# A change to a kernel

A Trainium2 kernel in raw Bass. Each change is traced through the code before it is run; then its result is given, and at the end why.

## The inputs

From the reference program:

~~~python
kernel_name = 'mk_flamingo_gated_d2_seqx_r2_f53e9f'
~~~

The reference program's inputs, by name, type and shape:

~~~text
x: float32 [8, 512, 512]
ctx_1024: float32 [8, 120, 512]
mask_BxS2_ik0: int32 [8, 120]
g_xattn: float32 [2]
g_ffn: float32 [2]
L0_xattn_W_q: float32 [512, 512]
L0_xattn_W_k: float32 [512, 512]
L0_xattn_W_v: float32 [512, 512]
L0_xattn_W_o: float32 [512, 512]
L0_ffn_Wc: float32 [512, 32, 4]
L0_ffn_bc: float32 [32, 4]
L0_ffn_W1: float32 [32, 4, 512, 32]
L0_ffn_b1: float32 [32, 4, 32]
L0_ffn_W2: float32 [32, 4, 512, 32]
L0_ffn_b2: float32 [32, 4, 512]
L1_xattn_Wq: float32 [512, 512]
L1_xattn_bq: float32 [512]
L1_xattn_Wk: float32 [512, 512]
L1_xattn_bk: float32 [512]
L1_xattn_Wv: float32 [512, 512]
L1_xattn_bv: float32 [512]
L1_xattn_Wo: float32 [512, 512]
L1_xattn_bo: float32 [512]
L1_ffn_W_r: float32 [512, 512]
L1_ffn_W_k: float32 [512, 512]
L1_ffn_W_v: float32 [512, 512]
L1_ffn_mu_r: float32 [512]
L1_ffn_mu_k: float32 [512]
~~~

## The kernel

This version passes the check below. Parts that the changes do not touch are left out, as marked.

~~~python
from collections import namedtuple
from contextlib import ExitStack
import concourse.bass as bass
import numpy as np
from concourse import mybir
ALU = mybir.AluOpType
ACT = mybir.ActivationFunctionType
AX = mybir.AxisListType
F32 = mybir.dt.float32
F32R = mybir.dt.float32r
I32 = mybir.dt.int32
P = 128
B, T, D = 8, 512, 512
S2 = 120
H, DK = 16, 32
C = D // P
NT = T // P
HJ = P // DK
ES, EF, G = 128, 32, 32
NG = B * T // G
GB = T // G
GT = P // G
NTILE = B * NT
EJ = P // EF
EK = ES // EJ
EPS = 1e-5
SCALE = 1.0 / float(np.sqrt(np.float32(DK)))
BIG = 1e30
RG = 2
RING = 8
def f(ap):
    return ap.bitcast(F32)
# ... lines 33 to 45 stand in the diff
FFN_ROOMS = [("a1_wqh", (0, 16 * KB), "f_wh0 f_wl0"), ("a1_pr", (0, 16 * KB), "f_wh1 f_wl1"),
             ("a1_rp", (0, 32 * KB), "f_x4"), ("a1_xn", (0, 8 * KB), "f_mix"), ("a1_permb", (0, 8 * KB), "f_xn"),
             ("a1_x", (2 * X_SPAN, 8 * KB), "f_dif"), ("a1_x", (X_SPAN, 8 * KB), "f_xmkh"),
             ("a1_xth", (-32, 16 * KB + 32), "f_xt f_xmkl"), ("a1_qh", (0, 8 * KB), "f_xmrh"),
             ("a1_ql", (0, 8 * KB), "f_xmrl"), ("a1_bc", (0, 16 * KB), "f_wh2 f_wl2"),
             ("a1_woh", (0, 16 * KB), "f_kh f_kl"), ("a1_ath", (0, 8 * KB), "f_th"), ("a1_atl", (0, 8 * KB), "f_ka f_kk"),
             ("a1_pvs", (0, 4 * KB), "f_tmp"), ("e_b1", (0, 400), "f_mu f_gate f_stats f_mv f_mark f_ve f_rstd")]
HALF = B // 2
Engines = namedtuple("Engines", "sync gpsimd scalar vector tensor")
# ... lines 55 to 61 stand in the diff
Behind = namedtuple("Behind", "load act dve pe")
Front = namedtuple("Front", "cleared half_written written groups_read spare_banks banks")
Prepared = namedtuple("Prepared", "load_x load_weight load_constants high_parts low_parts tanh_gate power first_token "
                                  "mixes_low transposed mixes_high norm_first mixes_first transposes banks_back")
class Place:
    def __init__(self, nc, start, end):
        self.nc, self.here, self.end, self.at = nc, start, end, {}
    def __call__(self, name, shape, dt=F32):
        at = -(-self.here // 32) * 32
        self.here = at + 4 * int(np.prod(shape[1:]))
        assert self.here <= self.end, (name, self.here - self.end)
        self.at[name] = at
        return self.nc.alloc_sbuf_tensor_at(name, shape, dt, offset=at)
    def over(self, name, shape, other, dt=F32):
        return self.nc.alloc_sbuf_tensor_at(name, shape, dt, offset=self.at[other])
class Steps:
    def __init__(self, eng, sem, base=0):
        self.eng, self.sem, self.base, self.n = eng, sem, base, 0
# ... lines 80 to 82 left out
    def link(self, ins):
        self.count(ins)
        self.eng.wait_ge(self.sem, self.base + self.n)
# ... lines 86 to 108 left out
def keys_and_values(nc, sb, sem, bank, ctx_t, weights, biases, mask, mask_t, x, kh_d, kl_d, v_d, norms_d, following):
# ... lines 110 to 113 left out
    w_hl = [(sb(f"kv_wh{i}", [P, C, D], F32R), sb(f"kv_wl{i}", [P, C, D], F32R)) for i in range(3)]
    wh, wl = [a for a, _ in w_hl], [a for _, a in w_hl]
    raw = [sb.over(f"kv_raw{i}", [P, C, D], f"kv_wl{i}") for i in range(3)]
    ch, cl, craw = sb("kv_ch", [P, C, N], F32R), sb("kv_cl", [P, C, N], F32R), sb("kv_craw", [P, C, N])
    held, dropped = sb("kv_held", [P, N]), sb("kv_dropped", [P, N])
    fill = held
    kh, kl = sb("kv_kh", [P, NK, HALF], F32R), sb("kv_kl", [P, NK, HALF], F32R)
    vo = sb("kv_vo", [S2, NV, D + 1])
    bk, bv, bv_hl, low_row = sb("kv_bk", [P, C]), sb("kv_bv", [2, D]), sb("kv_bv_hl", [2, D], F32R), sb("kv_low_row", [2, 1])
    one, ones = sb("kv_one", [2, S2]), sb("kv_ones", [2, S2], F32R)
    mcol_i, vm = sb("kv_mcol_i", [S2, B], I32), sb("kv_vm", [S2, B])
    share, empty, mean = sb("kv_share", [P, B]), sb("kv_empty", [P, B]), sb("kv_mean", [P, C, B])
    stats, mv, mark = sb("kv_stats", [P, NT, 6]), sb("kv_mv", [P, NT, 2]), sb("kv_mark", [P, 1])
    ve, mhalf, norms = sb("kv_ve", [P, NT]), sb("kv_mhalf", [P, NT]), sb("kv_norms", [P, B, 2, NT])
    xb, mask_i = sb("kv_xb", [P, NX, NT, D]), sb("kv_mask_i", [P, N], I32)
# ... lines 129 to 145 left out
    def sync(sp):
# ... lines 147 to 153 left out
        def store_k(lay, u):
            n, m, half = 8 * lay + u, u // 2, u % 2
            rows, cols = slice(m * P, (m + 1) * P), slice(half * HALF, (half + 1) * HALF)
# ... lines 157 to 174 left out
        for n, (lay, kind, u) in enumerate(units):
# ... lines 176 to 199 left out
            if n == 23:
                for stored in norm_st[1:3]:
                    sp.wait_ge(stored, 16)
# ... lines 203 to 210 left out
    def gpsimd(pool):
        steps = Steps(pool, pchain)
        pool.memset(mhalf[:, :], -0.5)
        pool.memset(vo[:, :, D:D + 1], 1.0)
# ... lines 215 to 227 left out
    def scalar(act):
# ... lines 229 to 236 left out
        for n, (lay, kind, u) in enumerate(units):
# ... lines 238 to 242 left out
            if kind == "v" and lay:
# ... lines 244 to 246 left out
                act.activation(vo[:, k, D:D + 1], vm[:, u:u + 1], ACT.Copy)
                act.activation(vo[:, k, 0:D], bank[n % NB][0:S2, :], ACT.Copy, scale=vm[:, u:u + 1]).then_inc(v_done, 1)
            else:
                act.wait_ge(full[n % NB], n // NB + 1)
                if kind == "v":
# ... lines 252 to 254 left out
                    act.activation(vo[:, k, 0:D], bank[n % NB][0:S2, :], ACT.Copy).then_inc(v_done, 1)
# ... lines 256 to 268 left out
    def vector(dve):
# ... lines 270 to 274 left out
        def mask_tables():
# ... lines 276 to 278 left out
            steps.link(dve.tensor_reduce(share[:, :], held[:, :].rearrange("p (b s) -> p b s", s=S2), AX.X, ALU.add))
# ... lines 280 to 286 left out
        def norm(j):
# ... lines 288 to 300 left out
            dve.tensor_scalar(ve[:, :], mv[:, :, 1], EPS, None, ALU.add).then_inc(ve_done, 1)
        low_parts(wh[SLOT[0]], wl[SLOT[0]], raw[SLOT[0]], 0)
        low_parts(ch, cl, craw, C)
        for n, (lay, kind, u) in enumerate(units):
# ... lines 305 to 311 left out
            if kind == "k":
# ... lines 313 to 315 left out
                if lay:
                    dve.scalar_tensor_tensor(out=kl[:, k, :], in0=src[:, 0:HALF], scalar=bk[:, u // 2:u // 2 + 1],
                                             in1=f(kh[:, k, :]), op0=ALU.add, op1=ALU.subtract).then_inc(k_lo, 1)
                else:
                    dve.tensor_tensor(kl[:, k, :], src[:, 0:HALF], f(kh[:, k, :]), ALU.subtract).then_inc(k_lo, 1)
            if n == BIAS:
# ... lines 322 to 325 left out
                dve.scalar_tensor_tensor(out=bv_hl[:, :], in0=f(bv_hl[:, :]), scalar=low_row[:, 0:1], in1=bv[:, :],
                                         op0=ALU.mult, op1=ALU.add).then_inc(bv_done, 1)
# ... lines 328 to 331 left out
            if n in MEANS:
                for c in MEANS[n]:
                    ins = dve.tensor_reduce(mean[:, c], craw[:, c].rearrange("p (b s) -> p b s", s=S2), AX.X, ALU.add)
                steps.link(ins)
                of = slice(MEANS[n][0], MEANS[n][-1] + 1)
                steps.link(dve.tensor_tensor(mean[:, of], mean[:, of],
                                             share[:, :].unsqueeze(1).broadcast_to([P, len(MEANS[n]), B]), ALU.mult))
            if n in FILLS:
# ... lines 340 to 345 left out
                dve.tensor_tensor(craw[:, c], craw[:, c], fill[:, :], ALU.add).then_inc(filled, 1)
# ... lines 347 to 359 left out
    def tensor(pe):
        for n, (lay, kind, u) in enumerate(units):
# ... lines 362 to 368 left out
            if kind == "k":
                m, half = u // 2, u % 2
                cols = slice(half * HALF, (half + 1) * HALF)
# ... lines 372 to 380 left out
            else:
                cols = slice(u * S2, (u + 1) * S2)
# ... lines 383 to 393 left out
class Tiles:
    def __init__(self, nc, before, rooms):
        self.nc, self.rooms, self.places = nc, rooms, {}
        self.before = {name: at for place in before for name, at in place.at.items()}
    @property
    def at(self):
        return {name: at for place in self.places.values() for name, at in place.at.items()}
# ... lines 401 to 407 left out
    def over(self, name, shape, other, dt=F32):
        return self.nc.alloc_sbuf_tensor_at(name, shape, dt, offset=self.at[other])
class Uses:
    def __init__(self, before, turn, last, after=(), first=None):
        self.before, self.turn, self.last, self.after = before, turn, last, after
        self.first = turn if first is None else first
    def n(self, i, kind, k):
# ... lines 415 to 417 left out
        at = [x for x, name in enumerate(names) if name == kind][k]
        if i is None:
            return at
        at += len(self.before)
        if known and i == 0:
            return at
        if known and i == B:
            return at + len(self.first) + len(self.turn) * (B - 2) + len(self.last)
        return i * len(self.turn) + (at + len(self.first) - len(self.turn))
def attention(nc, lay, io, early, late, sem, eight, after, front=None, turned_place=None):
    route, merge = lay == 0, lay == 1
    if route:
        S = Uses(["score"], ["score"] * 3 + ["bc"] + ["max"] * C + ["score"], ["score"] * 3 + ["bc"])
# ... lines 431 to 436 left out
        S = Uses(["score"], ["score"] * 3 + ["ln1", "bc"] + ["max"] * C + ["score"],
                 ["score"] * 3 + ["bc"])
# ... lines 439 to 449 left out
    shapes = dict(
        wqh=([P, C, D], F32R), wql=([P, C, D], F32R), woh=([P, C, D], F32R), wol=([P, C, D], F32R),
        kl=([P, C, S2], F32R), mpick=([P, C, S2], F32R), kbd=([P, C, HJ * S2], F32R), vals=([S2, D + 1], F32),
# ... lines 453 to 457 left out
        xn=([P, NT, D], F32), x=([P, XS, NT, D] if route else [P, XS, X_SPAN // 4], F32), xr=([P, C, T], F32), mr=([P, 2 * T], F32), wch=([P, C, ES], F32R),
        wcl=([P, C, ES], F32R), bcol=([P, 1], F32), tie=([P, G], F32), lg=([P, T], F32), gmax=([P, GB], F32),
        perm=([P, T], F32), chosen=([P, NT, ES], F32), bq=([P, C], F32), bo=([P, D], F32), b2h=([ES, D], F32R), b2s=([ES, D], F32),
        b2l=([ES, D], F32R), rp=([ES, NT, GT, D], F32), permb=([ES, T], F32R), sums=([S2, H, DK], F32),
# ... lines 462 to 468 left out
    if route:
        allot(early, "wqh wql kl mpick kbd vals pick bc mx xr wch wcl bcol tie nstats nmv nmark nve nn mt " + small)
        allot(late, "qh ql xth xtl woh wol pr ath atl pvs rs rx lg gmax perm chosen xn x")
# ... lines 472 to 479 left out
    raw_q, raw_o = early.over(n_("raw_q"), [P, C, D], n_("wql")), late.over(n_("raw_o"), [P, C, D], n_("wol"))
    if merge:
        xs = xs[:, :, 0:NT * D].rearrange("p x (t d) -> p x t d", d=D)
    place_of = lambda j: j % XS if route else (j + 2) % XS
    if route:
# ... lines 485 to 487 left out
        raw_c = early.over(n_("raw_c"), [P, C, ES], n_("wcl"))
        sums = pick
    else:
        bq, bo, b2h, b2l, b2s, rp, permb, sums = (tile[n] for n in "bq bo b2h b2l b2s rp permb sums".split())
        b2 = early.over(n_("b2"), [ES, D], n_("b2l"))
    blank = xr[:, 0, :] if route else late.over(n_("blank"), [P, C * P], n_("bc"))[:, :]
    picks = blank[:, 0:C * S2].rearrange("p (c s) -> p c s", c=C)
    xn_0 = None if route else late.over(n_("xn_0"), [P, NT, D], n_("ql"))
# ... lines 496 to 498 left out
    x_in, x_st = sem(n_("x_in")), sem(n_("x_st"))
# ... lines 500 to 509 left out
    if route:
        xr_in, xn_st, perm_st, chosen_st = (sem(n_(s)) for s in ("xr_in", "xn_st", "perm_st", "chosen_st"))
# ... lines 512 to 522 left out
    prior = lambda i: None if first_turn(i) else i - 1
    ahead_by = lambda i, n: not isinstance(i, int) or i < B - n
    def turns(eng, turn, last=1, begin=2 if route else 1):
        for i in range(begin):
            turn(i)
        with eng.Fori(begin, B - last) as i:
# ... lines 529 to 534 left out
    def load_x(sp, j, sem_=x_in):
# ... lines 536 to 647 left out
    def low_parts(eng, i):
        hi, lo, raw = ((wqh, wql, raw_q), (woh, wol, raw_o))[i]
        for c in range(C):
            eng.wait_ge(w_hi[i], c + 1)
            eng.tensor_tensor(lo[:, c], raw[:, c], f(hi[:, c]), ALU.subtract).then_inc(w_lo[i], 1)
# ... lines 653 to 675 left out
    def turned(i, c):
        if i is not None:
            return f"s{c}", S.n(i, "ln1", 0)
        return FOUR[c][0], FOUR[c][1].n(None, "ln1", 0)
    def load_behind(sp, u):
# ... lines 681 to 696 left out
            sp.dma_start(bo[:, :], io["bo"].partition_broadcast(P)).then_inc(bo_in, 16)
        if u == 22:
            for k, uses in TW:
                sp.wait_ge(full[k], uses.n(None, "merge", 1) + 1)
            load_perm(sp, 1)
            for t in range(NT):
                load_experts(sp, 1, t)
        if u == 24:
            load_x(sp, 1)
# ... lines 706 to 715 stand in the diff
                load_x(sp, j, x_first[j])
        else:
            for q in range(4):
                front.written(sp, q)
            load_output_weight(sp)
            front.groups_read(sp, 3)
            sp.dma_start(b2s[:, :], io["b2"]).then_inc(b2_in, 16)
        def store_normed(i):
            sp.dma_start(tokens(io["xn_out"][i - 1]), xn[:, :, :]).then_inc(xn_st, 16)
        def store_perm(i):
            sp.wait_ge(permed, i)
            sp.dma_start(io["perm"][:, bass.ds((i - 1) * T, T)], perm[:, :]).then_inc(perm_st, 16)
# ... lines 728 to 730 left out
        def turn(i):
            last, tail = last_turn(i), route and not first_turn(i)
            ahead = not last and not (isinstance(i, int) and i == B - 2)
            if route and last:
                for k, uses in WV:
                    sp.wait_ge(full[k], uses.n(B - 2, "q", 1) + 1)
                sp.wait_ge(xn_st, 16 * (B - 2))
                sp.wait_ge(chosen_st, 16 * (B - 2))
                sp.wait_ge(x_st, 16 * (B - 3))
                after[0].load_ahead(sp, 0)
            if merge and last:
                for k, uses in WV:
                    sp.wait_ge(full[k], uses.n(B - 2, "q", 1) + 1)
                sp.wait_ge(x_st, 16 * (B - 2))
# ... lines 745 to 772 left out
            if route and ahead_by(i, XS - 1):
                if tail:
                    sp.wait_ge(x_st, 16 * i)
# ... lines 776 to 779 left out
            if merge and ahead:
                if not first_turn(i):
                    sp.wait_ge(x_st, 16 * i)
# ... lines 783 to 799 left out
            sp.dma_start(tokens(io["x_out"][i]), xs[:, place_of(i)]).then_inc(x_st, 16)
        sp.wait_ge(const, 4)
        turns(sp, turn, XS - 1 if route else 2, 2)
        if route:
# ... lines 804 to 806 left out
            sp.wait_ge(xn_st, 16 * B)
# ... lines 808 to 811 left out
            sp.wait_ge(perm_st, 16 * B)
        sp.wait_ge(x_st, 16 * B)
    def gpsimd(pool):
# ... lines 815 to 821 left out
        def add_bias(j):
            pool.wait_ge(normed, NT * (j + 1))
            for t in range(NT):
                pool.tensor_tensor(xs[:, place_of(j), t], xs[:, place_of(j), t], bo[:, :], ALU.add)\
                    .then_inc(bo_added, 1)
        def add_experts_bias(j, ts):
            if isinstance(j, int) and j == 2 and 0 in ts:
                pool.wait_ge(b2_in, 16)
            for t in ts:
                pool.wait_ge(rp_in[t], 16 * GT * (j + 1))
                for a in range(GT):
                    pool.tensor_tensor(rp[:, t, a], rp[:, t, a], b2s[:, :], ALU.add).then_inc(rp_biased, 1)
        def weigh_sums(i):
            pool.wait_ge(v_in, 16 * (i + 1))
            pool.tensor_tensor(sums[:, :, :].rearrange("s h r -> s (h r)"), pick[:, :, :].rearrange("s h r -> s (h r)"),
                               v[:, D:D + 1].broadcast_to([S2, H * DK]), ALU.mult).then_inc(sums_done, 1)
# ... lines 838 to 883 left out
    def scalar(act, step_of=None):
        def turned_high(i, cs):
            for c in cs:
                k, use = turned(i, c)
# ... lines 888 to 984 left out
                after[0].high_parts(act, 1)
                after[0].mixes_high(act, 0, 1)
                after[0].high_parts(act, 2)
        def behind(act, p):
            if p == 20:
                act.wait_ge(front.cleared, 1)
            if p == 22:
                act.wait_ge(w_in[2], 16)
# ... lines 993 to 999 stand in the diff
            if p in QUERIES_AT:
                queries(None, (QUERIES_AT.index(p),))
            if p == ROWS_AT:
                negated_max(None)
        if step_of is not None:
            return behind(act, step_of)
        turns(act, turn, 2 if route else 1)
        if route:
            every = range(4)
            after[0].evict_act(act, 0, 0, every)
            after[0].evict_act(act, 0, 1, every)
            second_norm(B, (0, 1))
            after[0].evict_act(act, 0, 2, every)
            second_norm(B, (2, 3))
            after[0].evict_act(act, 0, 3, every)
            after[0].evict_act(act, 0, 4, every)
# ... lines 1016 to 1022 stand in the diff
            steps.count(dve.memset(mark[:, t:t + 1], 0.0))
            return dve.bn_stats(stats[:, t, :], x[:, t, :])
        def variance(steps, count, ins):
            steps.link(ins)
            steps.count(dve.memset(mark[:, NT:NT + 1], 0.0))
            for t in range(NT):
                ins = dve.bn_aggr(mv[:, t, :], stats[:, t, :])
            steps.link(ins)
            if not (isinstance(count, int) and count == 0):
                dve.wait_ge(rstd_done, count)
            dve.tensor_scalar(ve[:, :], mv[:, :, 1], EPS, None, ALU.add).then_inc(ve_done, 1)
# ... lines 1034 to 1043 left out
        def later_variance(i):
# ... lines 1045 to 1053 left out
            dve.tensor_scalar(nve[:, :], nmv[:, :, 1], EPS, None, ALU.add).then_inc(nve_done, 1)
        NCHAIN = 4
        def apply(x, count, to=xn):
            if route and not (isinstance(count, int) and count == 0):
                dve.wait_ge(xn_st, 16 * count)
# ... lines 1059 to 1062 left out
        def merged(steps, i, j, t):
# ... lines 1064 to 1068 left out
            dve.scalar_tensor_tensor(out=xt, in0=bank[k][:, :], scalar=gate[:, 1:2], in1=xt,
                                     op0=ALU.mult, op1=ALU.add).then_inc(free[k], 1)
            dve.wait_ge(free[k], uses.n(i, "merge", t // 2) + 1)
            return statistics(steps, xs[:, place_of(j)], t)
        def turned_low(i, j, cs):
            for c in cs:
                k, _ = turned(i, c)
# ... lines 1076 to 1083 left out
        def queries(j, ms):
            for m in ms:
                k = WV[m % 2][0]
                dve.wait_ge(q_hi, C * j + m + 1)
                src, dst = bank[k][:, :], ql[:, m]
                if merge:
                    ins = dve.scalar_tensor_tensor(out=dst, in0=src, scalar=bq[:, m:m + 1], in1=f(qh[:, m]),
                                                   op0=ALU.add, op1=ALU.subtract)
                else:
                    ins = dve.tensor_tensor(dst, src, f(qh[:, m]), ALU.subtract)
                ins.then_inc(free[k], 1)
        def maxima(i, r, ts=range(NT)):
            for t in ts:
                k, use = max_bank(i, r, t)
                dve.wait_ge(full[k], use + 1)
                dve.tensor_reduce(mx[:, t, :, r], bank[k][:, 0:HJ * S2].rearrange("p (a s) -> p a s", a=HJ),
                                  AX.X, ALU.max).then_inc(free[k], 1)
        def begin(dve, n):
            if n == 22:
                steps = Steps(dve, dchain)
                dve.wait_ge(const, 1)
                steps.link(dve.tensor_reduce(part[:, :], ident[:, :].rearrange("p (a b) -> p b a", b=2)[:, 1, :], AX.X,
                                             ALU.add))
# ... lines 1107 to 1109 left out
            if n in MAXIMA_AFTER:
                maxima(None, *MAXIMA_AFTER[n])
# ... lines 1112 to 1115 left out
        def behind(dve, p):
            if p == 20:
                dve.wait_ge(front.cleared, 1)
            if p == 26:
                steps = Steps(dve, dchain)
                dve.wait_ge(const, 1)
                steps.link(dve.tensor_reduce(part[:, :], ident[:, :].rearrange("p (a b) -> p b a", b=2)[:, 1, :], AX.X,
                                             ALU.add))
# ... lines 1124 to 1127 left out
            if p == MERGE_AT:
                steps = Steps(dve, dchain, 2)
                for t in range(NT):
                    ins = merged(steps, None, 0, t)
                variance(steps, 0, ins)
                apply(xs[:, place_of(0)], 0, xn_0)
                low_parts(dve, 0)
            if p == NORM_AT:
                turned_low(None, 0, range(C))
# ... lines 1137 to 1143 stand in the diff
        if step_of is not None:
            return behind(dve, step_of)
        BEFORE = 2 if route else 2 + NT + 3
        def choose(steps, i):
            dve.wait_ge(full["t"], TB.n(i, "logits", 0) + 1)
            grouped = lambda a: a.rearrange("p (n t) -> p n t", t=G)
            dve.scalar_tensor_tensor(out=grouped(lg[:, :]), in0=grouped(bank["t"][:, :]),
                                     scalar=bcol[:, 0:1],
                                     in1=tie[:, :].unsqueeze(1).broadcast_to([P, GB, G]),
                                     op0=ALU.add, op1=ALU.add).then_inc(free["t"], 1)
            dve.wait_ge(free["t"], TB.n(i, "logits", 0) + 1)
            steps.link(dve.tensor_reduce(gmax[:, :], grouped(lg[:, :]), AX.X, ALU.max))
            if not (isinstance(i, int) and i == 1):
                dve.wait_ge(perm_st, 16 * (i - 1))
            dve.tensor_tensor(grouped(perm[:, :]), grouped(lg[:, :]),
                              gmax[:, :].unsqueeze(2).broadcast_to([P, GB, G]), ALU.is_equal)\
# ... lines 1160 to 1162 left out
        def turn(i):
# ... lines 1164 to 1186 left out
            else:
                dve.wait_ge(x_st, 16 * (B - 1))
# ... lines 1189 to 1194 left out
            dve.scalar_tensor_tensor(out=rx[:, :], in0=f(rx[:, :]), scalar=part[:, 0:1], in1=rs[:, :],
                                     op0=ALU.mult, op1=ALU.add).then_inc(free["m"], 1)
# ... lines 1197 to 1208 left out
            if not last:
                queries(j, (1, 2))
                maxima(i, 0)
                maxima(i, 1, (0, 1))
                queries(j, (3,))
                maxima(i, 1, (2, 3))
                maxima(i, 2)
            for t in range(NT):
# ... lines 1217 to 1226 left out
                dve.scalar_tensor_tensor(out=xt, in0=bank[k][:, :], scalar=gate[:, 0:1], in1=xt,
                                         op0=ALU.mult, op1=ALU.add).then_inc(free[k], 1)
# ... lines 1229 to 1231 left out
                if t == 0 and not last:
                    maxima(i, 3)
# ... lines 1234 to 1236 left out
                after[0].mixes_first(dve, 1)
                after[0].low_parts(dve, 2)
        dve.wait_ge(const, 4)
        turns(dve, turn, 3 if route else 1)
        if route:
            steps = Steps(dve, dchain, BEFORE + FIRST + TURN * (B - 1))
            apply(xs[:, place_of(B - 1)], B - 1)
            second_norm(B, range(C))
# ... lines 1245 to 1251 stand in the diff
            for c in cs:
                k, use = turned(i, c)
                pe.wait_ge(free[k], use)
                src = xn_0 if i is None else xn
                for t in range(NT):
                    last = pe.transpose(bank[k][:, t * P:(t + 1) * P], src[:, t, c * P:(c + 1) * P],
                                        ident[:, :])
                last.then_inc(full[k], 1)
# ... lines 1260 to 1268 left out
        def first_ready(i):
            def ready(c):
                if route:
                    pe.wait_ge(xt_lo, C * (0 if i is None else i + 1) + c + 1)
                else:
                    k, use = turned(i, c)
# ... lines 1275 to 1278 left out
        def queries(i, m):
            k, uses = WV[m % 2]
            pe.wait_ge(free[k], uses.n(i, "q", m // 2))
            cols = slice(m * P, (m + 1) * P)
# ... lines 1283 to 1301 left out
        def scores(i, j, g):
# ... lines 1303 to 1309 left out
            for n, rhs in enumerate((qh[:, g], ql[:, g], qh[:, g], mt[:, :])):
                if g == 0 and n == 3:
                    pe.wait_ge(free["t"], TB.n(i, "mt", 0) + 1)
                for b in range(HJ):
                    at = slice(b * DK, (b + 1) * DK)
                    lhs = kbd[at, g, b * S2:(b + 1) * S2] if n < 2 else (kl if n == 2 else mpick)[at, g, :]
                    ins = pe.matmul(bank[f"s{b}"][0:S2, :], lhs, rhs[at], start=(n == 0), stop=(n == 3))
                    if n == 3:
                        ins.then_inc(full[f"s{b}"], 1)
        def merge_tile(i, j, t):
# ... lines 1320 to 1323 left out
            out, cols = bank[k], slice(t * P, (t + 1) * P)
# ... lines 1325 to 1336 left out
        def behind(pe, p):
            if p == 20:
                pe.wait_ge(front.cleared, 1)
            if p == MERGE_AT:
                pe.wait_ge(e_lo, 1)
                front.spare_banks(pe)
                for t in range(NT):
                    merge_tile(None, 0, t)
            if p == NORM_AT:
                first_norm(None, range(C))
            if p in QUERIES_AT:
                m = QUERIES_AT.index(p)
                if m == 0:
# ... lines 1350 to 1359 stand in the diff
            if p == 2 * EK - 1:
                pe.wait_ge(const, 4)
                front.banks(pe)
                scores(None, 0, 0)
        def begin(pe, n):
            if n == 23:
                pe.wait_ge(w_lo[0], C)
            if n in MAXIMA_AFTER:
                if n == 24:
                    pe.wait_ge(kbd_in, 16 * HJ)
                r, ts = MAXIMA_AFTER[n]
                for t in ts:
# ... lines 1372 to 1385 left out
        def choices(i):
            pe.wait_ge(permed, i)
            pe.wait_ge(free["t"], TB.n(i, "chosen", 0))
            for t in range(NT):
                last = pe.transpose(bank["t"][:, t * ES:(t + 1) * ES], perm[:, t * P:(t + 1) * P], ident[:, :])
            last.then_inc(full["t"], 1)
        def turn(i):
# ... lines 1393 to 1415 left out
            def spread():
# ... lines 1417 to 1419 left out
                for g in range(C):
                    for q in range(C):
                        at = slice(q * DK, (q + 1) * DK)
                        ins = pe.matmul(bank[f"s{q}"][:, g * TQ:(g + 1) * TQ], bc[at, g, :], rx[at, :], start=True,
# ... lines 1424 to 1473 left out
            for t in range(NT):
                k, uses = WV[t % 2]
                pe.wait_ge(free[k], uses.n(i, "o", t // 2))
                out, cols = bank[k][:, :], slice(t * P, (t + 1) * P)
# ... lines 1478 to 1492 left out
        if route:
# ... lines 1494 to 1497 left out
            after[0].gather(pe, 0, 0)
            after[0].gather(pe, 0, 1)
            second_norm(B, (0, 1))
            after[0].gather(pe, 0, 2)
            second_norm(B, (2, 3))
            after[0].gather(pe, 0, 3)
            logits(B)
            after[0].gather(pe, 0, 4)
            choices(B)
            after[0].gather(pe, 0, 5)
            after[0].gather(pe, 0, 6)
            pe.wait_ge(free["t"], TB.n(B, "chosen", 0) + 1)
            after[0].gather(pe, 0, 7)
# ... lines 1511 to 1517 left out
    ahead = Ahead(load_weights, load_first, load_first_keys, load_second, load_output_weight, constants, first_norm, query_weights_high, query_weights_low,
                  first_norm_high, first_norm_low,
                  lambda act, n: scalar(act, n), lambda dve, n: vector(dve, n), lambda pe, n: tensor(pe, None, n))
    return Engines(sync, gpsimd, scalar, vector, tensor), ahead
def experts(nc, sb, sem, eight, io, behind):
    XQ = NTILE // 4
    WG, WE = EK // 4, 4 * EJ
    SETS, TS = NTILE // 4, 4
# ... lines 1526 to 1541 stand in the diff
    x_in = [[sem(f"e_x_in{i}{q}") for q in range(4)] for i in range(2)]
    chosen_in, w1_in, b1_in = [sem(f"e_chosen_in{q}") for q in range(4)], [sem(f"e_w1_in{w}") for w in range(RW)], \
        sem("e_b1_in")
    relued = sem("e_relued")
    cleared = sem("e_cleared")
    w2_in, out_st = [sem(f"e_w2_in{g}") for g in range(4)], [sem(f"e_out_st{i}") for i in range(RO)]
    def use(n, a):
        u = 4 * n + a
        return u % RB, u // RB
    def uses(b, n):
        return len(range(b, 4 * n, RB))
    def on_act(s, a):
        return a < 2 or (a == 2 and s % 2 == 0)
    def slot(u):
        return ring[u % RO // 2][:, u % 2]
    def expert(k, a):
# ... lines 1558 to 1564 stand in the diff
    def load_tokens(sp, c, q):
        sp.dma_start(xc[c % 2][:, q * XQ:(q + 1) * XQ], io["xn"][q * XQ:(q + 1) * XQ].rearrange(
            "n p d -> p n d")[:, :, c * P:(c + 1) * P]).then_inc(x_in[c % 2][q], 16)
    def load_choices(sp, q):
        tiles = slice(q * XQ, (q + 1) * XQ - (NT if q == 3 else 0))
        sp.dma_start(chosen[:, tiles], io["chosen"][:, tiles]).then_inc(chosen_in[q], 16)
    def load_w1(sp, r):
        c, w = r // WG, r % WG
        sp.dma_start(w1[:, r % RW], io["w1"][c * P:(c + 1) * P, w * WE * EF:(w + 1) * WE * EF].rearrange(
            "p (e f) -> p e f", f=EF)).then_inc(w1_in[r % RW], 16)
    def load_w2(sp, g, q):
        n = KS // 4
        ks = slice(q * n, (q + 1) * n)
        sp.dma_start(w2[g][:, ks], io["w2"].rearrange("(g k p) d -> g p k d", p=P, k=KS)[g][:, ks]).then_inc(w2_in[g], 16)
    def load_ahead(sp, part):
        if part == 0:
# ... lines 1581 to 1584 left out
            for r in range(RW):
# ... lines 1586 to 1591 left out
                load_tokens(sp, 1, q)
    def sync(sp):
        for c in range(C):
            for s in range(SETS):
                for a in range(4):
                    b, n = use(SETS * c + s, a)
                    sp.wait_ge(g_full[b], n + 1)
                if s % 2 and c + 2 < C:
                    load_tokens(sp, c + 2, s // 2)
# ... lines 1601 to 1609 stand in the diff
        for u in range(EK):
            for p in (2 * u, 2 * u + 1):
                for q in range(2):
                    b, n = result_bank(p, q)
                    sp.wait_ge(g_free[b], n + 1)
            sp.dma_start(io["rp"][2 * u // EK][u % (EK // 2)], slot(u)).then_inc(out_st[u % RO], 16)
            behind[0].load(sp, u)
    def half_written(sp):
        for q in range(RO):
            sp.wait_ge(out_st[q], 16 * (EK // 2 // RO))
    def written(eng, q):
# ... lines 1621 to 1635 stand in the diff
            dst, src = gathered(c, s, a)
            dve.tensor_copy(dst, src).then_inc(g_free[b], 1)
    def scalar(act):
        def results(p):
            u = p // 2
            if p % 2 == 0 and u >= RO:
                act.wait_ge(out_st[u % RO], 16 * (u // RO))
            for q in range(2):
                if result_on_act(p, q):
                    b, n = result_bank(p, q)
                    act.wait_ge(g_full[b], n + 1)
                    act.activation(slot(u)[:, 2 * (p % 2) + q], gbank[b][:, :], ACT.Copy).then_inc(g_free[b], 1)
            behind[0].act(act, p)
        for c in range(1, C):
            for s in range(SETS):
                evict_act(act, c, s, [a for a in range(4) if on_act(s, a)])
        for w in range(WG):
            part = inner[:, 4 * w:4 * w + 4, :]
            act.wait_ge(h_free[w % 2], (WG * (C - 1) + w) // 2 + 1)
# ... lines 1655 to 1658 left out
        for p in range(2 * (WG - EARLY), 2 * EK):
            results(p)
    def vector(dve):
        def results(p):
# ... lines 1663 to 1665 left out
            for q in range(2):
                if not result_on_act(p, q):
                    b, n = result_bank(p, q)
                    dve.wait_ge(g_full[b], n + 1)
                    dve.tensor_copy(slot(u)[:, 2 * (p % 2) + q], gbank[b][:, :]).then_inc(g_free[b], 1)
            behind[0].dve(dve, p)
        def add(c, w):
            part = inner[:, 4 * w:4 * w + 4, :]
            dve.wait_ge(h_full[w % 2], (WG * c + w) // 2 + 1)
            src = hbank[w % 2][:, :].rearrange("p (k n) -> p k n", n=NG)
            if c == 0:
                before = b1[:, 4 * w:4 * w + 4].unsqueeze(2).broadcast_to([P, 4, NG])
                if w == 0:
                    dve.wait_ge(b1_in, 16)
            else:
                before = part
# ... lines 1682 to 1690 stand in the diff
        for p in range(2 * (WG - EARLY), 2 * EK):
            results(p)
    def gather(pe, c, s):
        if c == 0 and s % 2 == 0:
            pe.wait_ge(chosen_in[s // 2], 16)
        if s % 2 == 0:
            pe.wait_ge(x_in[c % 2][s // 2], 16 * (c // 2 + 1))
        for a in range(4):
            b, n = use(SETS * c + s, a)
            pe.wait_ge(g_free[b], n)
        for t in range(TS):
            for a in range(4):
                rows = slice(a * G, (a + 1) * G)
                b, _ = use(SETS * c + s, a)
                ins = pe.matmul(gbank[b][:, t * ES:(t + 1) * ES], xc[c % 2][rows, TS * s + t, :],
                                chosen[rows, TS * s + t, :], start=True, stop=True)
                if t == TS - 1:
                    ins.then_inc(g_full[b], 1)
    def tensor(pe):
        def hidden(c, w):
            if w == 0:
                for b in range(RB):
                    pe.wait_ge(g_free[b], uses(b, SETS * (c + 1)))
            r = WG * c + w
            pe.wait_ge(w1_in[r % RW], 16 * (r // RW + 1))
# ... lines 1716 to 1724 stand in the diff
            k, h = p % EK, p // EK
            if k % 4 == 0:
                pe.wait_ge(relued, k // 4 + 1)
            if k % KS == 0:
                pe.wait_ge(w2_in[k // KS], 16 * 4)
            for q in range(2):
                b, n = result_bank(p, q)
                pe.wait_ge(g_free[b], n)
            for a in range(EJ):
                rows, (q, c) = slice(a * EF, (a + 1) * EF), divmod(a, 2)
                b, _ = result_bank(p, q)
                ins = pe.matmul(gbank[b][c * NH:(c + 1) * NH, :], inner[rows, k, h * NH:(h + 1) * NH],
                                w2[k // KS][rows, k % KS, :], start=True, stop=True, skip_group_check=True)
                if c:
# ... lines 1739 to 1748 stand in the diff
        for p in range(2 * (WG - EARLY), 2 * EK):
            results(p)
    def clear(pool, numbers):
        b, n = use(2 * SETS, 0)
        pool.wait_ge(g_full[b], n + 1)
        pool.sem_clear(numbers)
        pool.drain().then_inc(cleared, 1)
        pool.wait_ge(relued, WG)
    def groups_read(pool, number):
        b, n = result_bank(EK + number * KS - 1, 1)
        pool.wait_ge(g_full[b], n + 1)
    def spare_banks(pe):
        for b in (4, 5):
            pe.wait_ge(g_free[b], uses(b, SETS * C))
        for w in range(2):
            pe.wait_ge(h_free[w], WG * C // 2)
    def banks(pe):
        for q in range(2):
            for p in (2 * EK - 2, 2 * EK - 1):
                b, n = result_bank(p, q)
                pe.wait_ge(g_free[b], n + 1)
    return Engines(sync, gpsimd=clear, scalar=scalar, vector=vector, tensor=tensor), \
        Begun(load_ahead, gather, evict_act, evict_dve, on_act, chosen), \
        Front(cleared, half_written, written, groups_read, spare_banks, banks)
def feed_forward(nc, tile, sem, eight, ident, mhalf, io):
    BANK = dict(f_k0=0, f_k1=1, f_v0=2, f_v1=3, f_t0=6, f_t1=5, f_r0=7, f_r1=4)
    TURN_BANK = ("f_t0", "f_t1", "f_v0", "f_v1")
    def turned(i, c):
        if i is None:
            return TURN_BANK[c % 2], c // 2
        return TURN_BANK[c], i + 2 if c < 2 else 3 * i + 1
# ... lines 1780 to 1782 left out
    wh, wl = ([tile(f"f_{n}{i}", [P, C, D], F32R) for i in range(3)] for n in ("wh", "wl"))
    raws = [tile.over(f"f_raw{i}", [P, C, D], f"f_wl{i}") for i in range(3)]
    mu, gate = tile("f_mu", [P, 2, C]), tile("f_gate", [P, 1])
    x4 = tile("f_x4", [P, 4, NT, D])
    xn = tile("f_xn", [P, NT, D])
# ... lines 1788 to 1795 left out
    th, tmp = tile("f_th", [P, NT, D]), tile("f_tmp", [P, 2, D])
    bank = {k: eight[i] for k, i in BANK.items()}
    full, free = {k: sem(k + "_full") for k in BANK}, {k: sem(k + "_free") for k in BANK}
    w_in, c_in, x_in, x_st = [sem(f"f_w_in{i}") for i in range(3)], sem("f_c_in"), sem("f_x_in"), sem("f_x_st")
# ... lines 1800 to 1802 left out
    stored = sem("f_stored")
# ... lines 1804 to 1818 left out
    def low_parts(eng, i):
        for c in range(C):
            eng.wait_ge(w_hi[i], c + 1)
            eng.tensor_tensor(wl[i][:, c], raws[i][:, c], f(wh[i][:, c]), ALU.subtract).then_inc(w_lo[i], 1)
# ... lines 1823 to 1839 left out
    def transposed(act, i, chunks=range(C)):
        for c in chunks:
            k, use = turned(i, c)
# ... lines 1843 to 1848 left out
    def norm(dve, steps, x, j):
# ... lines 1850 to 1857 left out
        dve.tensor_scalar(ve[:, :], mv[:, :, 1], EPS, None, ALU.add).then_inc(ve_done, 1)
# ... lines 1859 to 1862 left out
    def mixes(dve, steps, i, j, a):
        for c in range(C):
            if a == 0:
                k, use = turned(i, c)
# ... lines 1867 to 1870 left out
            dve.scalar_tensor_tensor(out=mix[:, a, c % 2], in0=dif[:, c], scalar=mu[:, a, c:c + 1],
                                     in1=xt[:, c, 0:T], op0=ALU.mult, op1=ALU.add).then_inc(mixed[a], 1)
# ... lines 1873 to 1880 left out
    def transposes(pe, i, chunks=range(C)):
        pe.wait_ge(xn_done, NT * (1 if i is None else i + 2))
        for c in chunks:
            k, use = turned(i, c)
# ... lines 1885 to 1891 left out
    def sync(sp):
        def turn(i):
            if not isinstance(i, int):
                sp.wait_ge(x_st, 16 * i)
                sp.sem_inc(stored, 1)
# ... lines 1897 to 1899 left out
            sp.dma_start(io["out"][i].rearrange("(t p) d -> p t d", p=P), x4[:, i % 4]).then_inc(x_st, 16)
# ... lines 1901 to 1904 left out
        sp.wait_ge(x_st, 16 * B)
# ... lines 1906 to 1950 left out
    def vector(dve):
# ... lines 1952 to 1955 left out
        def turn(i):
# ... lines 1957 to 1969 left out
            for t in range(NT):
                dve.wait_ge(free[f"f_r{t % 2}"], 2 * i + t // 2 + 1)
                dve.wait_ge(full[f"f_v{t % 2}"], out_use(i, t) + 1)
                dve.scalar_tensor_tensor(out=tmp[:, t % 2], in0=th[:, t], scalar=1.0, in1=bank[f"f_v{t % 2}"][:, :],
                                         op0=ALU.add, op1=ALU.mult).then_inc(free[f"f_v{t % 2}"], 1)
                dve.wait_ge(free[f"f_v{t % 2}"], out_use(i, t) + 1)
                xt_ = x4[:, i % 4, t]
                dve.scalar_tensor_tensor(out=xt_, in0=tmp[:, t % 2], scalar=gate[:, 0:1], in1=xt_,
                                         op0=ALU.mult, op1=ALU.add).then_inc(out_done, 1)
# ... lines 1979 to 1982 left out
    def tensor(pe, banks_read):
        pe.wait_ge(w_lo[0], C)
        def turn(i):
            pe.wait_ge(mix_lo[0], C * (i + 1))
            for m in range(C):
                cols = slice(m * P, (m + 1) * P)
# ... lines 1989 to 1996 left out
            for t in range(NT):
                cols = slice(t * P, (t + 1) * P)
# ... lines 1999 to 2003 left out
            for t in range(NT):
                cols = slice(t * P, (t + 1) * P)
# ... lines 2006 to 2014 left out
def build(nc, a, out):
# ... lines 2016 to 2018 left out
    kh_d = [dram(f"s_kh{i}", (D, N)) for i in range(2)]
    kl_d = [dram(f"s_kl{i}", (D, N)) for i in range(2)]
    v_d = [dram(f"s_v{i}", (N, D + 1)) for i in range(2)]
    x1_d, x3_d, xn_d = dram("s_x1", (B, T, D)), dram("s_x3", (B, T, D)), dram("s_xn", (B, T, D))
    norms_d = dram("s_norms", (B, P, 2, NT))
    perm_d = dram("s_perm", (ES, B * T))
    chosen_d = dram("s_chosen", (P, NTILE, ES))
    rp_d = [dram(f"s_rp{i}", (EK // 2, P, EJ, D)) for i in range(2)]
# ... lines 2027 to 2033 left out
    with ExitStack() as ctx:
# ... lines 2035 to 2037 left out
        WQ = 4 * 2 * C * D
        spaces = dict(late=Place(nc, split, top), weights=Place(nc, base, split), tables=Place(nc, base + 32 + WQ, split))
        behind, later = [], []
        ex, begun, front = experts(nc, spaces, sem, eight, dict(
            chosen=chosen_d, xn=xn_d.rearrange("b (t p) d -> (b t) p d", p=P), w1=a["w1"], b1=a["b1"], w2=a["w2"],
            rp=rp_d), behind)
        mine = len(sem.held)
        l0, ahead = attention(nc, 0, first, Place(nc, base, split), Place(nc, split, top), sem, eight, [begun],
                              turned_place=Place(nc, top - 4 * KB - 32, top))
# ... lines 2047 to 2094 left out
def kernel(**inputs):
# ... lines 2096 to 2099 left out
    by_use = lambda a: a.reshape(EK // 2, 2, 2, 2, *a.shape[2:]).transpose(0, 2, 3, 1, *range(4, a.ndim + 2))\
        .reshape(ES, *a.shape[2:])
    arrays = dict(
        x=g["x"], x_t=g["x"].transpose(0, 2, 1), ctx_t=g["ctx_1024"].reshape(B * S2, D).T, mask=g["mask_BxS2_ik0"], mask_t=g["mask_BxS2_ik0"].T,
        g_xattn=g["g_xattn"], g_ffn=g["g_ffn"],
        q0=g["L0_xattn_W_q"].T, k0=g["L0_xattn_W_k"].T, v0=g["L0_xattn_W_v"].T, o0=g["L0_xattn_W_o"].T,
        wc=g["L0_ffn_Wc"].reshape(D, ES), bc=g["L0_ffn_bc"].reshape(ES),
        w1=by_use(g["L0_ffn_W1"]).transpose(1, 0, 2).reshape(D, ES * EF),
        b1=by_use(g["L0_ffn_b1"]).reshape(EK, P).T,
        w2=by_use(g["L0_ffn_W2"]).transpose(0, 2, 1).reshape(ES * EF, D),
        b2=g["L0_ffn_b2"].reshape(ES, D),
# ... lines 2111 to 2121 left out
    out = nc.dram_tensor("out", (B, T, D), F32, kind="ExternalOutput").ap()
    build(nc, aps, out)
    return run_bass_kernel_spmd(nc, [feed], core_ids=[0]).results[0]["out"]
~~~

## The check

Each version is built for the chip and then run in the instruction-level simulator with its race detector on. The run must end, and the outputs must be finite and agree with the reference within bounds. A version can fail by a data race, a semaphore race, a deadlock, NaN or inf, wrong values, a read of memory that it has not written, or a refusal by the build. The simulator fills memory that was never written with NaN and refuses most reads of bytes that still belong to an earlier tile.

## Change 1, to the kernel above

~~~diff
--- before.py
+++ after.py
@@ -33,13 +33,14 @@
 EARLY_BYTES = 56800
 KB = 1024
 X_SPAN = 24 * KB + 32
+ROWS = 64 * KB - 64
 SECOND_ROOMS = [("e_chosen", (0, 16 * KB), "a1_woh a1_wol"), ("e_xc1", (0, 16 * KB), "a1_xn a1_ath"),
                 ("e_inner", (0, 16 * KB), "a1_pr"),
                 ("e_inner", (16 * KB, 7600), "a1_mx a1_ident a1_kl a1_mpick a1_rs a1_rx"),
-                ("e_gt0", (0, 3 * X_SPAN), "a1_x"), ("e_gt0", (8 * KB, 8 * KB), "a1_bc a1_b2s"),
-                ("e_gt0", (16 * KB, 8 * KB + 32), "a1_vals a1_pick a1_mt a1_sums"),
-                ("e_gt0", (32 * KB + 32, 16 * KB), "a1_pvs a1_atl"), ("e_gt0", (56 * KB + 64, 8 * KB), "a1_ql"),
-                ("e_gt0", (64 * KB + 64, 64 * KB - 96),
+                ("e_gt", (ROWS, 3 * X_SPAN), "a1_x"), ("e_gt", (ROWS + 8 * KB, 8 * KB), "a1_bc a1_b2s"),
+                ("e_gt", (ROWS + 16 * KB, 8 * KB + 32), "a1_vals a1_pick a1_mt a1_sums"),
+                ("e_gt", (ROWS + 32 * KB + 32, 16 * KB), "a1_pvs a1_atl"), ("e_gt", (ROWS + 56 * KB + 64, 8 * KB), "a1_ql"),
+                ("e_gt", (0, ROWS),
                  "a1_rp a1_wqh a1_wql a1_permb a1_b2h a1_b2l a1_bo a1_kbd a1_mhalf a1_gate a1_part a1_stats a1_mv a1_mark "
                  "a1_ve a1_rstd a1_bq"),
                 ("e_xc0", (0, 16 * KB), "a1_xth a1_xtl"), ("e_w1", (0, 8 * KB), "a1_qh")]
@@ -55,7 +56,8 @@
 LN_STEPS = 4
 QUERIES_AFTER = {23: (0, 1), 24: (2,), 26: (3,)}
 MAXIMA_AFTER = {n: ((n - 24) // 2, (0, 1) if n % 2 == 0 else (2, 3)) for n in range(24, 32)}
-MERGE_AT, NORM_AT, QUERIES_AT, MAXIMA_AT, ROWS_AT = 39, 40, (42, 44, 47, 51), (45, 49, 53, 55), 57
+MERGE_AT, WEIGHT_AT, NORM_AT, QUERIES_AT, ROWS_AT = 41, 43, 45, (47, 49, 51, 53), 58
+MAXIMA_AT = {49 + n: (n // 2, (0, 1) if n % 2 == 0 else (2, 3)) for n in range(8)}
 Ahead = namedtuple("Ahead", "load_weights load_first load_keys load_second load_output_weight constants first_norm query_weights_high query_weights_low first_norm_high "
                             "first_norm_low begin_act begin_dve begin_pe")
 Begun = namedtuple("Begun", "load_ahead gather evict_act evict_dve on_act chosen")
@@ -706,10 +708,6 @@
         if u == 28:
             load_v(sp, 0)
     HALF_U = EK // 2
-    def stored(eng):
-        eng.wait_ge(xn_st, 16 * B)
-        eng.wait_ge(x_st, 16 * B)
-        eng.wait_ge(perm_st, 16 * B)
     def sync(sp):
         if route:
             for j in range(3):
@@ -993,7 +991,7 @@
                 act.activation(b2h[:, :], b2[:, :], ACT.Copy).then_inc(e_hi, 1)
                 act.wait_ge(c_in, 16 * 3)
                 act.activation(gate[:, :], gate[:, :], ACT.Tanh).then_inc(gated, 1)
-            if p == MERGE_AT:
+            if p == WEIGHT_AT:
                 query_weights_high(act)
             if p == NORM_AT:
                 turned_high(None, range(C))
@@ -1016,7 +1014,6 @@
             choices_out(B)
             for s in range(5, B):
                 after[0].evict_act(act, 0, s, [a for a in every if after[0].on_act(s, a)])
-            stored(act)
     def vector(dve, step_of=None):
         steps = Steps(dve, dchain)
         def statistics(steps, x, t):
@@ -1137,7 +1134,7 @@
             if p in QUERIES_AT:
                 queries(0, (QUERIES_AT.index(p),))
             if p in MAXIMA_AT:
-                maxima(None, MAXIMA_AT.index(p))
+                maxima(None, *MAXIMA_AT[p])
             if p == 2 * EK - 1:
                 dve.wait_ge(bo_in, 16)
                 dve.tensor_scalar(bo[:, :], bo[:, :], gate[:, 0:1], None, ALU.mult).then_inc(bo_gated, 1)
@@ -1245,7 +1242,6 @@
             choose(steps, B)
             for s in range(5, B):
                 after[0].evict_dve(dve, 0, s, [a for a in range(4) if not after[0].on_act(s, a)])
-            stored(dve)
     def tensor(pe, banks_read=None, step_of=None):
         def first_norm(i, cs):
             pe.wait_ge(normed, NT * (1 if i is None else i + 2))
@@ -1350,10 +1346,10 @@
                     pe.wait_ge(w_lo[0], C)
                 queries(None, m)
             if p in MAXIMA_AT:
-                r = MAXIMA_AT.index(p)
-                if r == 0:
+                r, ts = MAXIMA_AT[p]
+                if p == min(MAXIMA_AT):
                     pe.wait_ge(kbd_in, 16 * HJ)
-                for t in range(NT):
+                for t in ts:
                     max_tile(None, 0, r, t)
             if p == ROWS_AT:
                 max_rows(None)
@@ -1526,16 +1522,18 @@
     RB, RO, KS, RW = 6, 4, 8, 4
     NH = NG // 2
     EARLY = 2
-    gt = [sb["late"](f"e_gt{i}", [P, ES, NG]) for i in range(2)]
+    EW, GS = ES // WG, NG // SETS
+    gt = sb["late"]("e_gt", [P, WG, WG, EW, GS])
+    w2_rest = sb["late"]("e_w2", [P, 4, KS * D])
     xc = [sb["late"]("e_xc0", [P, NTILE, P]), sb["tables"]("e_xc1", [P, NTILE, P])]
     w1, b1 = sb["late"]("e_w1", [P, RW, WE, EF]), sb["late"]("e_b1", [P, EK])
     inner = sb["tables"]("e_inner", [P, EK, NG])
     chosen = sb["weights"]("e_chosen", [P, NTILE, ES])
-    flat = gt[0][:, :, :].rearrange("p e n -> p (e n)")
     ring = [x[:, :, :].rearrange("p n d -> p (n d)").rearrange("p (q e d) -> p q e d", e=EJ, d=D) for x in (chosen, xc[1])]
     by_step = lambda a: a.rearrange("p (k d) -> p k d", d=D)
+    turned = lambda c: c % 2 == 1
     w2 = [by_step(xc[0][:, :, :].rearrange("p n d -> p (n d)"))] + \
-        [by_step(flat[:, 4 * KB * g:4 * KB * (g + 1)]) for g in range(3)]
+        [by_step(w2_rest[:, g, :]) for g in range(3)]
     gbank, hbank = [eight[i] for i in (0, 1, 2, 3, 4, 7)], [eight[i] for i in (5, 6)]
     g_full, g_free = [sem(f"e_g_full{i}") for i in range(RB)], [sem(f"e_g_free{i}") for i in range(RB)]
     h_full, h_free = [sem(f"e_h_full{i}") for i in range(2)], [sem(f"e_h_free{i}") for i in range(2)]
@@ -1558,7 +1556,7 @@
         q, c = divmod(a, 2)
         return 8 * (k // 2) + 4 * c + 2 * (k % 2) + q
     def result_on_act(p, q):
-        return q == 0 or (p >= EK and p % 2 == 1)
+        return q == 0 or (p >= EK and (p % 2 == 1 or MERGE_AT < p <= NORM_AT))
     def result_bank(p, q):
         b = 2 * (p % 2) + q
         return b, uses(b, SETS * C) + p // 2
@@ -1601,9 +1599,10 @@
                 if c:
                     sp.wait_ge(h_full[s % 2], (SETS * (c - 1) + s) // 2 + 1)
                     load_w1(sp, WG * (c - 1) + s + RW)
-                if c == C - 1:
-                    for q in (0, 1):
-                        load_w2(sp, s // 2, 2 * (s % 2) + q)
+                if (c == 1 and s >= 4) or c == 2:
+                    load_w2(sp, c + s // 4 - (c == 1), s % 4)
+                if c == C - 1 and s < 4:
+                    load_w2(sp, 0, s)
         for s in range(WG - RW):
             sp.wait_ge(h_full[s % 2], (SETS * (C - 1) + s) // 2 + 1)
             load_w1(sp, WG * (C - 1) + s + RW)
@@ -1621,15 +1620,21 @@
         eng.wait_ge(out_st[q], 16 * (EK // RO))
     def gathered(c, s, a):
         b, _ = use(SETS * c + s, a)
-        at = GB * s + TS * a
-        return gt[c % 2][:, :, at:at + TS], gbank[b][:, :].rearrange("p (t e) -> p e t", t=TS)
+        ts = slice(TS * a, TS * (a + 1))
+        dst = gt[:, :, s, :, ts] if turned(c) else gt[:, s, :, :, ts]
+        return dst, gbank[b][:, :].rearrange("p (t w e) -> p w e t", t=TS, w=WG)
+    def block_read(eng, c, s):
+        if c:
+            eng.wait_ge(h_full[s % 2], (WG * (c - 1) + s) // 2 + 1)
     def evict_act(act, c, s, banks):
+        block_read(act, c, s)
         for a in banks:
             b, n = use(SETS * c + s, a)
             act.wait_ge(g_full[b], n + 1)
             dst, src = gathered(c, s, a)
             act.activation(dst, src, ACT.Copy).then_inc(g_free[b], 1)
     def evict_dve(dve, c, s, banks):
+        block_read(dve, c, s)
         for a in banks:
             b, n = use(SETS * c + s, a)
             dve.wait_ge(g_full[b], n + 1)
@@ -1682,9 +1687,9 @@
             dve.tensor_tensor(part, src, before, ALU.add).then_inc(h_free[w % 2], 1)
         for c in range(1, C + 1):
             for s in range(SETS):
+                add(c - 1, s)
                 if c < C:
                     evict_dve(dve, c, s, [a for a in range(4) if not on_act(s, a)])
-                add(c - 1, s)
                 if c == C and s >= EARLY:
                     results(2 * (s - EARLY))
                     results(2 * (s - EARLY) + 1)
@@ -1716,9 +1721,10 @@
             pe.wait_ge(h_free[w % 2], (WG * c + w) // 2)
             for b in range(4):
                 for a in range(EJ):
-                    e = expert(4 * w + b, a)
-                    ins = pe.matmul(hbank[w % 2][a * EF:(a + 1) * EF, b * NG:(b + 1) * NG],
-                                    w1[:, r % RW, b * EJ + a, :], gt[c % 2][:, e, :], start=True, stop=True,
+                    e = expert(4 * w + b, a) - EW * w
+                    rhs = gt[:, w, :, e, :] if turned(c) else gt[:, :, w, e, :]
+                    out = hbank[w % 2][a * EF:(a + 1) * EF, b * NG:(b + 1) * NG].rearrange("p (s g) -> p s g", g=GS)
+                    ins = pe.matmul(out, w1[:, r % RW, b * EJ + a, :], rhs, start=True, stop=True,
                                     skip_group_check=True)
             ins.then_inc(h_full[w % 2], 1)
         def results(p):
@@ -1739,10 +1745,12 @@
                     ins.then_inc(g_full[b], 1)
             behind[0].pe(pe, p)
         for c in range(1, C + 1):
+            if c < C:
+                gather(pe, c, 0)
             for s in range(SETS):
-                if c < C:
+                hidden(c - 1, s)
+                if c < C and s:
                     gather(pe, c, s)
-                hidden(c - 1, s)
                 if c == C and s >= EARLY:
                     results(2 * (s - EARLY))
                     results(2 * (s - EARLY) + 1)
~~~

### Trace

1. Hunks in diff order.
 - Rooms: `ROWS = 64 * KB - 64`. The second layer's rooms move from `e_gt0` to `e_gt`, with `a1_x`, `a1_ql` and neighbours at `ROWS + ...` and the long list at `(0, ROWS)`.
 - Step constants: MERGE 41, WEIGHT 43, NORM 45, queries 47..53, rows 58. `MAXIMA_AT` becomes a dict over 49..56.
 - `stored` and its ACT and DVE calls go (`xn_st`, `x_st`, `perm_st`).
 - `query_weights_high` moves to WEIGHT_AT. The DVE and PE maxima are halved per step.
 - Experts: one `e_gt` [P,8,8,16,16] plus `e_w2` [P,4,4096]. `w2[1..3]` are in `e_w2`.
 - `result_on_act` takes p = 42 and 44 as well.
 - `load_w2` gets a new schedule.
 - `gathered` has two layouts and `block_read` waits on `h_full`.
 - DVE puts `add` before `evict_dve`. The hidden matmul gets new APs. PE runs hidden before gather.

2. Sizes. EK = 32, WG = 8, SETS = 8, NG = 128, EW = 16, GS = 16. `e_gt` is 8\*8\*16\*16\*4 = 64 KiB and `e_w2` is 4\*4096\*4 = 64 KiB. The old pair was 2\*64 KiB, so the late total is unchanged and `e_xc0` still starts 128 KiB after the first byte of `e_gt`.

3. Do writer and reader agree on the layout? For even c the write is `gt[:, s, :, :, ts]` and the read is `gt[:, :, w, e, :]`, both indexed (s, w, e, t). For odd c the write is `gt[:, :, s, :, ts]` and the read is `gt[:, w, :, e, :]`, both indexed (w, s, e, t). `expert(4w+b, a)` lies in 16w..16w+15, so subtracting `EW * w` gives 0..15. The group order 16s + 4a + t is kept. The values agree.

4. Can an eviction overwrite unread rows? Set (1,0) writes `gt[:, :, 0]`, which only hidden(0,0) reads; the wait is `h_full[0]` >= 1. Set (2,5) writes `gt[:, 5]`, read by hidden(1,5); the wait is `h_full[1]` >= (8+5)//2+1 = 7, and r = 13 is the seventh use of that bank. Set (3,7) waits for (16+7)//2+1 = 12, and r = 23 is the twelfth. These close. The increment rides on the last matmul, and the Trainium skill's tensor engine page says matmuls complete in program order.

5. Deadlock in the new order? PE runs gather(c,0), hidden(c-1,0), hidden(c-1,1), gather(c,1). hidden(c-1,0) needs `g_free` at `uses(b, 8c)`, all from evictions of chunks up to c-1, which ACT and DVE issue earlier. Evictions of (c,0) wait for hidden(c-1,0), so they cannot fill that count. gather(c,1) needs two banks of set (c,0), evicted after hidden(c-1,0). hidden(c-1,2) needs add(c-1,0), which is now ahead of evict_dve(c,0). No cycle.

6. New weight loads. At c = 1, s = 4..7, g = 1 + 1 - 1 = 1 and q = 0..3. At c = 2, g = 2 and then 3. At c = 3, s < 4, g = 0. Each group gets four loads, matching `16 * 4`. `w2[0]` is over `e_xc0`, whose last reader is gather(2,7), before the `g_full` of (3,0) that SP waits for. Closed.

7. Removed `stored`. It kept chunk 1 out of the old gt1 while first-layer tiles there were being stored. The experts' only writes into those upper 64 KiB are now `load_w2` on SP. SP itself ends the first layer with `sp.wait_ge(xn_st, 16 * B)`, `perm_st` and `x_st`. Chunk 1 now goes to the half that chunk 0 already overwrote. Closed.

8. Blocking at step 41. DVE `low_parts(dve, 0)` at p = 41 waits for `w_hi[0]`, now produced by ACT at p = 43. ACT first needs results 42 and 43. PE needs the banks of 40 and 41 freed: DVE frees that of (40, 1) before `behind(41)`, and ACT frees the others. Does DVE owe an eviction at 42 or 43? `result_on_act(42, 1)` is now true and 43 is odd, so no. ACT reaches 43 and DVE proceeds. The new clause in `result_on_act` supports this move.

9. Maxima. r = 0 at 49/50, r = 1 at 51/52, r = 2 at 53/54, r = 3 at 55/56. Queries m = 0..3 come at 47, 49, 51, 53, each before its maxima. PE and DVE read the same dict. Rows at 58 follow 56. Closed as far as printed.

10. Second-layer rooms, as offsets from the first byte of `e_gt` (K = KiB):
 - list: 0 .. 64K-64
 - x slot 0: 64K-64 .. 72K-64
 - bc/b2s: up to 80K-64
 - vals etc.: up to 88K-32
 - x slot 1: 88K-32 .. 96K-32
 - pvs/atl: 96K-32 .. 112K-32
 - x slot 2: 112K .. 120K
 - ql: ROWS + 56K + 64 = 120K .. 128K
 Slot 2 avoids `w2[3]`, which ends at 112K. No two used spans collide inside this layer, and `a1_xth` starts at 128K.

11. Does a later room reach outside its base tile? `("a1_xth", (-32, 16 * KB + 32), "f_xt f_xmkl")` starts 32 bytes before `a1_xth`, at 128K-32. In the old map ql ended at 64K+64 and the list at 64K+64+64K-96 = 128K-32, leaving exactly those 32 bytes free. In the new map `a1_ql` runs to 128K, and `("a1_ql", (0, 8 * KB), "f_xmrl")` puts `f_xmrl` at 120K .. 128K.

12. Are the 32 bytes used on both sides? The `f_xt` declaration is left out. The read `in1=xt[:, c, 0:T]` and the `first_token` helper point to C rows of T+1 columns: 4\*513\*4 = 8208 bytes, rounded to 8224, plus 8192 for `f_xmkl`, makes 16416 = 16K+32, the room exactly. So `f_xt` begins at the room's start. `f_xmrl`, one of four high/low parts over C by T, takes 4\*512\*4 = 8192 bytes and fills its room. The last eight tokens of its chunk 3 therefore share bytes with columns 0..7 of chunk 0 of `f_xt`, including the column before the first token.

13. Is the sharing ordered? `Prepared` holds `first_token`, `transposed` and `mixes_low`, so both tiles are live from the preparation on. `transposed(act, i)` has ACT fill `xt` for a following sequence, while PE multiplies the current sequence's `f_xmrl`. The printed transpose waits concern turn banks and `xn_done`; nothing there ties an `xt` write to the last PE read of `f_xmrl`, since the tiles were disjoint. The lines with the remaining waits are left out. Even if some wait orders them, the low part replaces the shifted token column, and the values would be wrong.

14. Weighing. The gather, hidden and weight-load rewrite closes, as do the step shift and the dropped store waits. The fault is the 32-byte overlap of `f_xt` and `f_xmrl` in the feed-forward part, caused by `ROWS` taking the spare 32 bytes before `e_xc0`. With the detector on, unordered accesses from different engines to those bytes should be reported before the outputs are compared. The forecast is a data race, with wrong values second. The uncertainty is in the undisplayed tile shapes and waits.

Verdict before the run: it fails with a data race (chance of passing: 17 in 100).

### Result

The version failed with a data race.

~~~text
RaceCondition: Single-core race (core 0)
WRITE(a1_ql_156) without proper synchronization with prior op WRITE(f_xt_208) which is Pool instruction #343, but this WRITE is only synchronized with Pool instructions through #333.
Prior Instruction I-2040 :  PL Memset out=[dt.float32@f_xt_208_set:[[2052, 128], [513, 4]]] mode=Const constant=0 
Current Instruction I-5469 : DVE TensorScalarPtr wait:S[a1_q_hi]>=R[DVE_tmp_5413] out=[dt.float32r@a1_ql_156_set+1536:[[2048, 128], [1, 512]]] in=[dt.float32@b4_set:[[512, 128], [1, 512]], dt.float32@a1_bq_175_set+3:[[4, 128], [1, 1]], dt.float32@a1_qh_155_set+1536:[[2048, 128], [1, 512]]] op0=AluOpType.add reverse0=False op1=AluOpType.subtract reverse1=False apply_transpose=False is_tensor_scalar_addr=False is_scalar_tensor_tensor=True is_tensor_tensor_scan=False negate_second_output=False  update:S[a1_free_v]++1
~~~

## Trying a fix

Step 11 has the bytes, but the clash reported is with `a1_ql`, not `f_xmrl`. Pool I-2040, instruction #343, clears column 0 of four 513-element rows of `f_xt`. DVE I-5469, ordered only through Pool #333, writes elements 1536..2047 of `a1_ql`. From the start of `e_gt`, the query room at `ROWS + 56 * KB + 64` covers 120K..128K; `f_xt` starts 32 bytes before `a1_xth`, likely at 128K-32. The change to `ROWS` brings this. Lowering all rooms would put `x` slot 2 on `w2[3]`, which ends at 112K. A repair can separate the query lows from the token column. Moving `a1_xth`, `a1_xtl` and `a1_qh` up 32 bytes does so and leaves the expert tiles in place; moving `f_gate` into the list's spare 32 bytes pays for it.

~~~diff
--- before.py
+++ after.py
@@ -41,8 +41,8 @@
                 ("e_gt", (ROWS + 16 * KB, 8 * KB + 32), "a1_vals a1_pick a1_mt a1_sums"),
                 ("e_gt", (ROWS + 32 * KB + 32, 16 * KB), "a1_pvs a1_atl"), ("e_gt", (ROWS + 56 * KB + 64, 8 * KB), "a1_ql"),
-                ("e_gt", (0, ROWS),
+                ("e_gt", (0, ROWS - 32),
                  "a1_rp a1_wqh a1_wql a1_permb a1_b2h a1_b2l a1_bo a1_kbd a1_mhalf a1_gate a1_part a1_stats a1_mv a1_mark "
                  "a1_ve a1_rstd a1_bq"),
-                ("e_xc0", (0, 16 * KB), "a1_xth a1_xtl"), ("e_w1", (0, 8 * KB), "a1_qh")]
+                ("e_xc0", (32, 16 * KB), "a1_xth a1_xtl"), ("e_w1", (32, 8 * KB), "a1_qh")]
 FFN_ROOMS = [("a1_wqh", (0, 16 * KB), "f_wh0 f_wl0"), ("a1_pr", (0, 16 * KB), "f_wh1 f_wl1"),
              ("a1_rp", (0, 32 * KB), "f_x4"), ("a1_xn", (0, 8 * KB), "f_mix"), ("a1_permb", (0, 8 * KB), "f_xn"),
@@ -51,5 +51,6 @@
              ("a1_ql", (0, 8 * KB), "f_xmrl"), ("a1_bc", (0, 16 * KB), "f_wh2 f_wl2"),
              ("a1_woh", (0, 16 * KB), "f_kh f_kl"), ("a1_ath", (0, 8 * KB), "f_th"), ("a1_atl", (0, 8 * KB), "f_ka f_kk"),
-             ("a1_pvs", (0, 4 * KB), "f_tmp"), ("e_b1", (0, 400), "f_mu f_gate f_stats f_mv f_mark f_ve f_rstd")]
+             ("a1_pvs", (0, 4 * KB), "f_tmp"), ("a1_x", (-32, 32), "f_gate"),
+             ("e_b1", (32, 368), "f_mu f_stats f_mv f_mark f_ve f_rstd")]
 HALF = B // 2
 Engines = namedtuple("Engines", "sync gpsimd scalar vector tensor")
~~~

`f_xt` now starts at 128K, where `a1_ql` and `f_xmrl` end. `a1_qh` and `f_xmrh` end 32 bytes into `e_b1`, where the small tiles now start; without `f_gate` they end where they did. The list fitted `64 * KB - 96` before, so its shortened room suffices. The risks are a left-out dependence on the old addresses, an unordered load of `f_gate` over the tail of `e_gt`, and another fault of the large change that this race hid. Chance of passing: 74 in 100.

The patched version passed the check.

The run confirms that the three shifted rooms, the shortened list room and the move of `f_gate` pass together; none was tested alone, and the patched version was not run on a chip. It cures the fault: the query lows and the token column share no byte, with no wait added and no part of the change undone. It gives up the list's spare 32 bytes. The order of `f_gate`'s load after the last reads of `e_gt` rests on left-out lines.

## Why change 1 failed

The deciding rule: where tiles placed by offset share bytes, any two accesses to those bytes by different instructions, of which at least one is a write, must be ordered, and a value still needed must not be overwritten. Nothing printed orders the Pool memset before the DVE eviction in `queries` for m = 3, whose last eight elements hold the shared 32 bytes.

In the passing kernel no order between these two was needed: `a1_ql` ended at 64 KiB + 64 and the long list at 128 KiB - 32, so no room of the second attention layer used the 32 bytes before `a1_xth`.

The Trainium skill's architecture page calls unsynchronised access to the same memory a real hazard, so a chip may lose a zero or a query low part; neither that nor its size was run.

The trace in hindsight. Partly the reported cause: step 11 decided it, with the 32 shared bytes and `a1_ql` running to 128K.
Step 14, "The fault is the 32-byte overlap of `f_xt` and `f_xmrl`": the reported pair is the Pool memset of `f_xt` against the DVE write of `a1_ql`, in an attention query eviction.
Step 12 inferred the shape of `f_xt`, whose declaration is left out; the message's row of 2052 = 4 * 513 elements confirms it. Step 13 rested on left-out waits, and its wrong values were not run.
The `f_xmrl` overlap follows from the same rooms; the patched version lacks it, since `f_xmrl` ends at 128 KiB where `f_xt` now begins. The pass also supports steps 3 to 9 in the simulator.

To carry over. When base tiles are merged and rooms re-offset, add up in bytes both neighbours of every room with a negative offset, and check the earlier layer's tenant of those bytes as well as the later one's.
